# Ordering of the row-maximum pipeline on the Vector engine in a fused pre-norm attention and ternary-FFN layer

A Trainium2 kernel in raw Bass, reviewed for correctness before it was run.

## The reference

~~~python
import numpy as np
import jax
import jax.numpy as jnp
def _softmax(x, axis=-1):
    return jax.nn.softmax(x, axis=axis)
def _gelu(x):
    return jax.nn.gelu(x, approximate=True)
def _silu(x):
    return jax.nn.silu(x)
def _sigmoid(x):
    return jax.nn.sigmoid(x)
def _layernorm(x, axis=-1, eps=1e-05):
    m = jnp.mean(x, axis=axis, keepdims=True)
    v = jnp.var(x, axis=axis, keepdims=True)
    return (x - m) / jnp.sqrt(v + eps)
def _scatter_add(tgt, idx, src, axis=0):
    return tgt.at[idx].add(src)
def _segment_sum(src, seg, n):
    return jax.ops.segment_sum(src, seg, n)
kernel_name = 'mk_seq_preln_d1_jaxref_r8_f2b9a6'
def setup_inputs(seed: int=0):
    np.random.seed(seed)
    _w = jnp.asarray
    def _L0_attn_setup():
        import jax, jax.numpy as jnp
        import numpy as np
        D_MODEL = 256
        N_HEADS = 16
        N_KV = 4
        GROUP = N_HEADS // N_KV
        D_K = D_MODEL // N_HEADS
        D_V = D_MODEL // N_KV
        THETA = 10000.0
        Q_DIM = N_HEADS * D_K
        K_DIM = N_KV * D_K
        V_DIM = N_KV * D_V
        def _apply_rope(t, sin, cos):
            half = t.shape[-1] // 2
            x1, x2 = (t[..., :half], t[..., half:])
            rot = jnp.concatenate([-x2, x1], axis=-1)
            return t * cos + rot * sin
        key = jax.random.key(seed)
        k1, k2, k3 = jax.random.split(key, 3)
        x = jax.random.normal(k1, (2, 256, D_MODEL), dtype=jnp.float32)
        W_attn = jax.random.normal(k2, (D_MODEL, Q_DIM + K_DIM + V_DIM), dtype=jnp.float32) * 0.02
        W_out = jax.random.normal(k3, (N_HEADS * D_V, D_MODEL), dtype=jnp.float32) * 0.02
        b_out = jnp.zeros((D_MODEL,), dtype=jnp.float32)
        return {'x': x, 'W_attn': W_attn, 'W_out': W_out, 'b_out': b_out}
    _L0_attn_in = _L0_attn_setup()
    def _L0_ffn_setup():
        import jax, jax.numpy as jnp
        import numpy as np
        EPS = 1e-08
        def _quantize(w):
            gamma = jnp.mean(jnp.abs(w))
            return jnp.clip(jnp.round(w / (gamma + EPS)), -1.0, 1.0)
        def _bitlinear(x, w):
            return jnp.matmul(x, _quantize(w).T)
        key = jax.random.key(seed)
        k1, k2, k3, k4 = jax.random.split(key, 4)
        d, h = (256, 704)
        x = jax.random.normal(k1, (4, 256, d), dtype=jnp.float32)
        w1 = jax.random.normal(k2, (h, d), dtype=jnp.float32)
        w2 = jax.random.normal(k3, (h, d), dtype=jnp.float32)
        w3 = jax.random.normal(k4, (d, h), dtype=jnp.float32)
        return {'x': x, 'w1': w1, 'w2': w2, 'w3': w3}
    _L0_ffn_in = _L0_ffn_setup()
    _d = {'L0_attn_x': _L0_attn_in['x'], 'L0_attn_W_attn': _L0_attn_in['W_attn'], 'L0_attn_W_out': _L0_attn_in['W_out'], 'L0_attn_b_out': _L0_attn_in['b_out'], 'L0_ffn_w1': _L0_ffn_in['w1'], 'L0_ffn_w2': _L0_ffn_in['w2'], 'L0_ffn_w3': _L0_ffn_in['w3']}
    _x0 = _d['L0_attn_x']
    _d['L0_attn_x'] = jax.random.normal(jax.random.fold_in(jax.random.key(seed), 1), (1, 2048, 256), dtype=_x0.dtype)
    del _x0
    return _d
def reference(L0_attn_x, L0_attn_W_attn, L0_attn_W_out, L0_attn_b_out, L0_ffn_w1, L0_ffn_w2, L0_ffn_w3):
    def _L0_attn_ref(x, W_attn, W_out, b_out):
        import jax, jax.numpy as jnp
        import numpy as np
        D_MODEL = 256
        N_HEADS = 16
        N_KV = 4
        GROUP = N_HEADS // N_KV
        D_K = D_MODEL // N_HEADS
        D_V = D_MODEL // N_KV
        THETA = 10000.0
        Q_DIM = N_HEADS * D_K
        K_DIM = N_KV * D_K
        V_DIM = N_KV * D_V
        def _apply_rope(t, sin, cos):
            half = t.shape[-1] // 2
            x1, x2 = (t[..., :half], t[..., half:])
            rot = jnp.concatenate([-x2, x1], axis=-1)
            return t * cos + rot * sin
        B, L, _ = x.shape
        qkv = x @ W_attn
        q = qkv[..., :Q_DIM].reshape(B, L, N_HEADS, D_K).transpose(0, 2, 1, 3)
        k = qkv[..., Q_DIM:Q_DIM + K_DIM].reshape(B, L, N_KV, D_K).transpose(0, 2, 1, 3)
        v = qkv[..., Q_DIM + K_DIM:].reshape(B, L, N_KV, D_V).transpose(0, 2, 1, 3)
        inv_freq = 1.0 / THETA ** (jnp.arange(0, D_K, 2, dtype=jnp.float32) / D_K)
        freqs = jnp.arange(L, dtype=jnp.float32)[:, None] * inv_freq[None, :]
        ang = jnp.concatenate([freqs, freqs], axis=-1)
        sin, cos = (jnp.sin(ang), jnp.cos(ang))
        q = _apply_rope(q.astype(jnp.float32), sin, cos).astype(x.dtype)
        k = _apply_rope(k.astype(jnp.float32), sin, cos).astype(x.dtype)
        qg = q.reshape(B, N_KV, GROUP, L, D_K)
        scores = jnp.einsum('bkgqd,bkld->bkgql', qg, k) / D_K ** 0.5
        probs = jax.nn.softmax(scores, axis=-1)
        ctx = jnp.einsum('bkgql,bkle->bkgqe', probs, v)
        ctx = ctx.reshape(B, N_HEADS, L, D_V).transpose(0, 2, 1, 3).reshape(B, L, N_HEADS * D_V)
        return ctx @ W_out + b_out
    def _L0_ffn_ref(x, w1, w2, w3):
        import jax, jax.numpy as jnp
        import numpy as np
        EPS = 1e-08
        def _quantize(w):
            gamma = jnp.mean(jnp.abs(w))
            return jnp.clip(jnp.round(w / (gamma + EPS)), -1.0, 1.0)
        def _bitlinear(x, w):
            return jnp.matmul(x, _quantize(w).T)
        x1 = _bitlinear(x, w1)
        x2 = _bitlinear(x, w2)
        hidden = jax.nn.sigmoid(x1) * x2
        return _bitlinear(hidden, w3)
    x = L0_attn_x
    x = x + _L0_attn_ref(_layernorm(x, axis=-1), L0_attn_W_attn, L0_attn_W_out, L0_attn_b_out)
    x = x + _L0_ffn_ref(_layernorm(x, axis=-1), L0_ffn_w1, L0_ffn_w2, L0_ffn_w3)
    return x
_drawn_inputs = setup_inputs
def setup_inputs(seed=0):
    import zlib
    import numpy as np
    out = dict(_drawn_inputs(seed))
    spreads = {'L0_attn_b_out': (0.0, 0.304)}
    factors = {'L0_attn_W_attn': 6.77, 'L0_attn_W_out': 7.555}
    for name, (base, spread) in spreads.items():
        noise = np.random.default_rng([zlib.crc32(name.encode()), seed]).standard_normal(out[name].shape)
        drawn = base * np.exp(spread * noise) if base else spread * noise
        out[name] = jnp.asarray(drawn.astype(out[name].dtype))
    for name, factor in factors.items():
        out[name] = (out[name] * factor).astype(out[name].dtype)
    return out
~~~

## The kernel before

This version failed with a data race:

~~~text
RaceCondition: Single-core race (core 0)
WRITE(MX) without proper synchronization with prior op READ(MX) which is DVE instruction #181, but this WRITE is only synchronized with DVE instructions through #180.
Prior Instruction I-1070 : DVE TensorReduce wait:S[x_read]>=32 out=[dt.float32@NM_set:[[4, 128], [1, 4]]] in=[dt.float32@MX_set:[[16, 128], [4, 4], [1, 4]]] op=AluOpType.max axis=AxisListType.X negate=True  update:S[nm_d]++1
Current Instruction I-1074 : DVE TensorReduce wait:S[x_ready]>=33 out=[dt.float32@MX_set:[[16, 128], [1, 1]]] in=[dt.float32@PS_set+2048:[[4096, 128], [1, 512]]] op=AluOpType.max axis=AxisListType.X  update:S[x_read]++1
~~~

~~~python
import concourse.bass as bass
from concourse import mybir
from contextlib import ExitStack
import numpy as np
fp32 = mybir.dt.float32
bf16 = mybir.dt.bfloat16
fp16 = mybir.dt.float16
u32 = mybir.dt.uint32
ALU = mybir.AluOpType
ACT = mybir.ActivationFunctionType
AX = mybir.AxisListType
L, D = 2048, 256
NH, NKV, DK, DV = 16, 4, 16, 64
HF = DK // 2
FF = 704
P = 128
NT = L // P
NC = L // 512
DC = D // P
NB = NH * NC
STEPS = NT // 2
KROWS = 6 * DK
MROW = KROWS
QROWS = KROWS + 4
SHIFT = 8.3125
VW = 130
POOLW = 640
FCH = [(i * P, min(P, FF - i * P)) for i in range((FF + P - 1) // P)]
OC = NH * DV // P
LN_VAR = 2 * NT + 1
DCH_BEFORE_END = LN_VAR + 5 + 9 * NC + 5
LN2_VAR = DCH_BEFORE_END + 3 * NT + 1
PRW = 129
TERMS = [(0, 0), (0, 1), (1, 0), (1, 1), (0, 2), (2, 0)]
def layer(nc, x, w_qkv, w_out, b_out, w1t, w2t, w3t, cos_t, sin_t, ident, out):
    q_parts = nc.dram_tensor("q_parts", (3, 2, P, L), bf16, kind="Internal").ap()
    k_parts = nc.dram_tensor("k_parts", (3, 2, NKV * HF, L), bf16, kind="Internal").ap()
    ctx = ExitStack()
    with ctx:
        def sb(name, shape, dt):
            return ctx.enter_context(nc.sbuf_tensor(name, shape, dt))
        def sem(name):
            return ctx.enter_context(nc.semaphore(name))
        QC = sb("QC", [P, NB, 512], bf16)
        KA = sb("KA", [P, NKV * L], bf16)
        VP = sb("VP", [P, NT, NKV, VW], fp16)
        PF = sb("PF", [P, 4, 1024], fp32)
        PR = sb("PR", [P, 4, 1024], fp16)
        MX = sb("MX", [P, 4, 4], fp32)
        NM = sb("NM", [P, 4], fp32)
        R1 = sb("R1", [P, 4], fp32)
        MP = sb("MP", [P, 4, 4], bf16)
        EV = sb("EV", [P, 4, 129], fp32)
        CS = sb("CS", [P, 4, DV], fp32)
        RR = sb("RR", [P, 4], fp32)
        XS = sb("XS", [P, NT, D], fp32)
        WO = sb("WO", [P, OC, D], fp32)
        W1Q = sb("W1Q", [P, DC, FF], fp16)
        W2Q = sb("W2Q", [P, DC, FF], fp16)
        W3Q = sb("W3Q", [P, len(FCH), D], fp16)
        RW1 = sb("RW1", [P, DC * FF], fp32)
        RW2 = sb("RW2", [P, DC * FF], fp32)
        RW3 = sb("RW3", [P, len(FCH) * D], fp32)
        PT = sb("PT", [P, 2, 3, 3, 512], bf16)
        ID = sb("ID", [P, P], fp32)
        IDB = sb("IDB", [P, P], bf16)
        ONES = sb("ONES", [P, P], fp32)
        BO = sb("BO", [P, D], fp32)
        ST = sb("ST", [P, NT, 6], fp32)
        MV = sb("MV", [P, NT, 2], fp32)
        RS = sb("RS", [P, 6, NT], fp32)
        WS = sb("WS", [P, 16], fp32)
        SC = sb("SC", [P, 8], fp32)
        QCF = QC[:, :, :].rearrange("p b n -> p (b n)").bitcast(fp32)
        XN = QCF[:, 0:4096].rearrange("p (t n) -> p t n", t=NT)
        XNT = QCF[:, 4096:8192].rearrange("p (c t) -> p c t", c=DC)
        COS = QCF[:, 8192:10240]
        SIN = QCF[:, 10240:12288]
        RT = QCF[:, 12288:16384].rearrange("p (s n) -> p s n", n=512)
        WQ = PR[:, :, :].rearrange("p a b -> p (a b)").bitcast(fp32)[:, 0:1152].rearrange("p (c n) -> p c n", c=DC)
        VF = PF[:, :, :].rearrange("p a b -> p (a b)")
        QF = QC[:, :, :].rearrange("p b n -> p (b n)").bitcast(fp32).rearrange("p (b i e) -> p b i e", b=NB, i=4)
        CT = KA[:, :].bitcast(fp32).rearrange("p (r i c t) -> p r i c t", r=2, i=2, c=OC)
        X2 = PF[:, :, :].rearrange("p a b -> p (a b)").rearrange("p (t n) -> p t n", t=NT)
        T2H = PR[:, :, :].rearrange("p a b -> p (a b)").rearrange("p (c t) -> p c t", c=DC)
        T2L = KA[:, 4096:8192].bitcast(fp16).rearrange("p (c t) -> p c t", c=DC)
        HP = QCF[:, 0:6144].bitcast(fp16).rearrange("p (r q f t) -> p r q f t", r=2, q=2, f=len(FCH))
        SG = QCF[:, 8192:9216].rearrange("p (r t) -> p r t", r=2)
        HD = QCF[:, 9216:11264].rearrange("p (r t) -> p r t", r=4)
        PHI = PF[:, :, :].rearrange("p a b -> p (a b)").bitcast(bf16)\
            .rearrange("p (a b two) -> p a b two", a=4, two=2)[:, :, :, 1]
        KAT = KA[:, :]
        PS = ctx.enter_context(nc.psum_tensor("PS", [P, 8, 512], fp32))
        SCO = PS[:, 0:4, :]
        ACC = PS[:, 6:8, :].rearrange("p b (i n) -> p (b i) n", i=2)
        MT = PS[:, 4, :].bitcast(bf16)
        xin = [sem(f"xin{j}") for j in range(NC)]
        (wq_in, tab_in, id_in, bo_in, wo_in) = map(sem, ("wq_in", "tab_in", "id_in", "bo_in", "wo_in"))
        rw_in = [sem(f"rw_in{i}") for i in range(3)]
        (ones_set, idb_set, cst_set) = map(sem, ("ones_set", "idb_set", "cst_set"))
        dch = sem("dch")
        (std_a, xn_ready, tr_ready, xnt_a, xnt_d) = map(sem, ("std_a", "xn_ready", "tr_ready", "xnt_a", "xnt_d"))
        (k_ready, q_ready, v_ready, v_sb, roped, hi_a, rem_d, mid_a, low_d) = map(sem, (
            "k_ready", "q_ready", "v_ready", "v_sb", "roped", "hi_a", "rem_d", "mid_a", "low_d"))
        parts_out = [sem(f"parts_out{i}") for i in range(2)]
        (ops_in, k_ones, amax_d, aall_p, vscale, v_hi, vp_ready) = map(sem, (
            "ops_in", "k_ones", "amax_d", "aall_p", "vscale", "v_hi", "vp_ready"))
        (wabs, wsum, wgam, pch) = map(sem, ("wabs", "wsum", "wgam", "pch"))
        s_ready = sem("s_ready")
        e_done = sem("e_done")
        x_ready = sem("x_ready")
        x_read = sem("x_read")
        nm_d = sem("nm_d")
        mt_ready = sem("mt_ready")
        m_rows = sem("m_rows")
        r_pool = sem("r_pool")
        r_dve = sem("r_dve")
        pv_done = sem("pv_done")
        evac = sem("evac")
        norm_d = sem("norm_d")
        (ct_ready, ct_a, ct_d, y_ready, y_read, t2_ready, t2_hi, t2_lo) = map(sem, (
            "ct_ready", "ct_a", "ct_d", "y_ready", "y_read", "t2_ready", "t2_hi", "t2_lo"))
        (x2_ready, std2_a, g_ready, sig_a, hid_d, hh_a, hl_d, o_ready, o_sb, o_out) = map(sem, (
            "x2_ready", "std2_a", "g_ready", "sig_a", "hid_d", "hh_a", "hl_d", "o_ready", "o_sb", "o_out"))
        block = ctx.enter_context(nc.Block())
        def kv_of(b):
            return b // (NB // NKV)
        def max_tiles(s):
            return [(1 if s < 2 else 2, (2 * s + 12) % 16 + n) for n in range(2)]
        def context_half(eng, copy, done, m, i, hp):
            eng.wait_ge(ct_ready, m + 1)
            if m >= 2 and hp == 0:
                eng.wait_ge(y_ready, 2 * (m - 1))
            copy(CT[64 * hp:64 * hp + 64, m % 2, i, :, :].rearrange("p (b c) t -> p b (c t)", b=2),
                 PS[64 * i:64 * i + 64, 2 * hp:2 * hp + 2, :]).then_inc(done, 1)
        @block.sync
        def _(sp):
            sp.dma_start(ID[:], ident).then_inc(id_in, 16)
            for j in range(NC):
                sp.dma_start(XS[:, 4 * j:4 * j + 4, :],
                             x[j * 512:(j + 1) * 512, :].rearrange("(t p) d -> p t d", p=P)).then_inc(xin[j], 16)
            sp.dma_start(WQ, w_qkv.rearrange("(c p) n -> p c n", p=P)).then_inc(wq_in, 16)
            sp.dma_start(COS, cos_t).then_inc(tab_in, 16)
            sp.dma_start(SIN, sin_t).then_inc(tab_in, 16)
            sp.dma_start(RW1[:, :].rearrange("p (c n) -> p c n", c=DC),
                         w1t.rearrange("(c p) n -> p c n", p=P)).then_inc(rw_in[0], 16)
            sp.dma_start(RW2[:, :].rearrange("p (c n) -> p c n", c=DC),
                         w2t.rearrange("(c p) n -> p c n", p=P)).then_inc(rw_in[1], 16)
            nf = FF // P
            sp.dma_start(RW3[:, 0:nf * D].rearrange("p (c n) -> p c n", c=nf),
                         w3t[0:nf * P, :].rearrange("(c p) n -> p c n", p=P)).then_inc(rw_in[2], 16)
            sp.dma_start(RW3[0:FF - nf * P, nf * D:], w3t[nf * P:, :]).then_inc(rw_in[2], 16)
            sp.dma_start(BO[:], b_out.partition_broadcast(P)).then_inc(bo_in, 16)
            sp.dma_start(WO[:, :, :], w_out.rearrange("(c p) n -> p c n", p=P)).then_inc(wo_in, 16)
            for i in range(3 * NC):
                j, t = divmod(i, 3)
                tok = slice(j * 512, (j + 1) * 512)
                sp.wait_ge(low_d, i + 1)
                if t == 0:
                    for h in range(2):
                        sp.dma_start(k_parts[:, h, :, tok].rearrange("q r n -> r q n"),
                                     PT[32 * h:32 * h + 32, j % 2, 0, :, :]).then_inc(parts_out[j % 2], 16)
                else:
                    sp.dma_start(q_parts[:, t - 1, :, tok].rearrange("q r n -> r q n"),
                                 PT[:, j % 2, t, :, :]).then_inc(parts_out[j % 2], 16)
            sp.wait_ge(parts_out[0], 128)
            sp.wait_ge(parts_out[1], 128)
            for g, (qp, kp) in enumerate(TERMS):
                for h in range(2):
                    r = 2 * HF * g + HF * h
                    sp.dma_start(KA[r:r + HF, :].rearrange("f (k t) -> f k t", k=NKV),
                                 k_parts[kp, h, :, :].rearrange("(k f) t -> f k t", f=HF)).then_inc(ops_in, 16)
                    sp.dma_start(QC[r:r + HF, :, :].rearrange("f (a b) n -> f a (b n)", a=NH),
                                 q_parts[qp, h, :, :].rearrange("(a f) t -> f a t", f=HF)).then_inc(ops_in, 16)
            for n in range(NT):
                sp.wait_ge(o_sb, n + 1)
                sp.dma_start(out[n * P:(n + 1) * P, :], XS[:, n, :]).then_inc(o_out, 16)
            sp.wait_ge(o_out, 16 * NT)
        @block.gpsimd
        def _(pool):
            nc.gpsimd.memset(RW3[64:128, (FF // P) * D:], 0.0).then_inc(pch, 1)
            pool.wait_ge(pch, 1)
            nc.gpsimd.memset(KA[MROW:MROW + 4, :], 1.0).then_inc(k_ones, 1)
            pool.wait_ge(k_ones, 1)
            nc.gpsimd.memset(ONES[:], 1.0).then_inc(ones_set, 1)
            nc.gpsimd.memset(VP[:, :, :, DV:DV + 1], 1.0).then_inc(cst_set, 1)
            nc.gpsimd.memset(MP[:, :, 3:4], SHIFT).then_inc(cst_set, 1)
            pool.wait_ge(amax_d, 1)
            nc.gpsimd.partition_all_reduce(SC[:, 1:2], SC[:, 0:1], P, bass.bass_isa.ReduceOp.max).then_inc(aall_p, 1)
            pool.wait_ge(wgam, 1)
            done = 1
            for i, (raw, q) in enumerate(((RW1, W1Q), (RW2, W2Q), (RW3, W3Q))):
                g = WS[:, 12 + i:13 + i]
                nc.gpsimd.tensor_scalar(raw[:, :], raw[:, :], g, -1.0, ALU.mult, ALU.max).then_inc(pch, 1)
                done += 1
                pool.wait_ge(pch, done)
                nc.gpsimd.tensor_scalar(raw[:, :], raw[:, :], 1.0, 12582912.0, ALU.min, ALU.add).then_inc(pch, 1)
                done += 1
                pool.wait_ge(pch, done)
                nc.gpsimd.tensor_scalar(q[:, :, :].rearrange("p c n -> p (c n)"), raw[:, :], -12582912.0, None,
                                        ALU.add).then_inc(pch, 1)
                done += 1
            pool.wait_ge(pch, done)
            def pool_block(b, first=False):
                for s in range(STEPS):
                    t = 8 * b + s
                    pool.wait_ge(e_done, t + 1)
                    if not (first and s < 4):
                        pool.wait_ge(pv_done, t - 3)
                    nc.gpsimd.tensor_tensor(PR[:, s % 4, 0:POOLW], PF[:, s % 4, 0:POOLW], PHI[:, s % 4, 0:POOLW],
                                            ALU.subtract).then_inc(r_pool, 1)
            pool_block(0, first=True)
            with pool.Fori(1, NB - 2) as b:
                pool_block(b)
            pool_block(NB - 2)
            pool_block(NB - 1)
        @block.scalar
        def _(act):
            act.wait_ge(dch, LN_VAR)
            nc.scalar.activation(RS[:, 1, :], RS[:, 0, :], ACT.Sqrt).then_inc(std_a, 1)
            for j in range(NC):
                act.wait_ge(tr_ready, j + 1)
                nc.scalar.copy(XNT[:, 0, j * 512:(j + 1) * 512], PS[:, 2 * j, :]).then_inc(xnt_a, 1)
            w_abs = (W1Q, W2Q, W3Q)
            for i, raw in enumerate((RW1, RW2, RW3)):
                act.wait_ge(rw_in[i], 16 if i < 2 else 32)
                if i == 2:
                    act.wait_ge(pch, 1)
                nc.scalar.activation(w_abs[i][:, :, :].rearrange("p c n -> p (c n)").bitcast(bf16), raw[:, :], ACT.Abs, accum_out=WS[:, i:i + 1]).then_inc(wabs, 1)
            def hi(i):
                j, t = divmod(i, 3)
                rows = 64 if t == 0 else P
                act.wait_ge(roped, i + 1)
                if i >= 6:
                    act.wait_ge(parts_out[j % 2], 64 * (j // 2))
                nc.scalar.copy(PT[0:rows, j % 2, t, 0, :], RT[0:rows, 2 + i % 3, :]).then_inc(hi_a, 1)
            def mid(i):
                j, t = divmod(i, 3)
                rows = 64 if t == 0 else P
                act.wait_ge(rem_d, i + 1)
                nc.scalar.copy(PT[0:rows, j % 2, t, 1, :], RT[0:rows, 5 + i % 3, :]).then_inc(mid_a, 1)
            for i in range(3 * NC + 1):
                if i < 3 * NC:
                    hi(i)
                if i >= 1:
                    mid(i - 1)
                if i < 3 * NC and i % 3 == 1:
                    for n in (2 * (i // 3), 2 * (i // 3) + 1):
                        act.wait_ge(v_ready, n + 1)
                        nc.scalar.copy(VF[:, n * 512:(n + 1) * 512], PS[:, 6 + n % 2, :]).then_inc(v_sb, 1)
            act.wait_ge(vscale, 1)
            nc.scalar.activation(VP[:, :, :, 0:DV].rearrange("p t k e -> p (t k) e"),
                                 VF.rearrange("p (a e) -> p a e", e=DV), ACT.Copy, scale=SC[:, 5:6]).then_inc(v_hi, 1)
            def take_out(b):
                act.wait_ge(pv_done, 8 * b + 8)
                nc.scalar.copy(EV[:, :, :], ACC[:, :, 0:129]).then_inc(evac, 1)
            def act_block(b, first=False):
                for s in range(STEPS):
                    t = 8 * b + s
                    act.wait_ge(s_ready, t + 1)
                    if not (first and s < 4):
                        act.wait_ge(pv_done, t - 3)
                    nc.scalar.activation(PF[:, s % 4, :].rearrange("p (k n) -> p k n", k=2),
                                         SCO[:, 2 * (s % 2):2 * (s % 2) + 2, :], ACT.Exp).then_inc(e_done, 1)
                    if s == 1 and not first:
                        take_out(b - 1)
            act.wait_ge(vp_ready, 1)
            act_block(0, first=True)
            with act.Fori(1, NB - 2) as b:
                act_block(b)
            act_block(NB - 2)
            act_block(NB - 1)
            take_out(NB - 1)
            for n in range(2 * (NT // 2)):
                context_half(act, nc.scalar.copy, ct_a, n // 2, 0, n % 2)
            act.wait_ge(dch, LN2_VAR)
            nc.scalar.activation(RS[:, 1, :], RS[:, 0, :], ACT.Sqrt).then_inc(std2_a, 1)
            for i in range(2 * NC):
                act.wait_ge(t2_ready, i + 1)
                nc.scalar.copy(T2H[:, i % 2, (i // 2) * 512:(i // 2) * 512 + 512], PS[:, i, :]).then_inc(t2_hi, 1)
            def hidden_hi(i):
                j, f = divmod(i, len(FCH))
                act.wait_ge(hid_d, i + 1)
                if j >= 2:
                    act.wait_ge(o_ready, 4 * (j - 1))
                rows = FCH[f][1]
                nc.scalar.copy(HP[0:rows, j % 2, 0, f, :], HD[0:rows, i % 4, :]).then_inc(hh_a, 1)
            NG = NC * len(FCH)
            for i in range(NG + 1):
                if i < NG:
                    rows = FCH[i % len(FCH)][1]
                    act.wait_ge(g_ready, i + 1)
                    if i >= 2:
                        act.wait_ge(hid_d, i - 1)
                    nc.scalar.activation(SG[0:rows, i % 2, :], PS[0:rows, 2 * (i % 3), :],
                                         ACT.Sigmoid).then_inc(sig_a, 1)
                if i >= 1:
                    hidden_hi(i - 1)
        @block.vector
        def _(dve):
            count = [0]
            def step(ins):
                ins.then_inc(dch, 1)
                count[0] += 1
                return count[0]
            def need(n):
                dve.wait_ge(dch, n)
            def rstd(std, mark):
                n = step(nc.vector.tensor_scalar(RS[:, 0, :], MV[:, :, 1], 1e-5, None, ALU.add))
                assert n == mark, n
                dve.wait_ge(std, 1)
                need(step(nc.vector.reciprocal(RS[:, 2, :], RS[:, 1, :])))
                need(step(nc.vector.tensor_tensor(RS[:, 3, :], RS[:, 2, :], RS[:, 2, :], ALU.mult)))
                need(step(nc.vector.tensor_tensor(RS[:, 4, :], RS[:, 3, :], RS[:, 0, :], ALU.mult)))
                need(step(nc.vector.tensor_scalar(RS[:, 3, :], RS[:, 4, :], -0.5, 1.5, ALU.mult, ALU.add)))
                need(step(nc.vector.tensor_tensor(RS[:, 5, :], RS[:, 2, :], RS[:, 3, :], ALU.mult)))
            for n in range(NT):
                if n % 4 == 0:
                    dve.wait_ge(xin[n // 4], 16)
                last = step(nc.vector.bn_stats(ST[:, n, :], XS[:, n, :]))
                if n >= 1:
                    need(last - 1 if n == 1 else last - 2)
                    step(nc.vector.bn_aggr(MV[:, n - 1, :], ST[:, n - 1, :]))
            need(count[0] - 1)
            need(step(nc.vector.bn_aggr(MV[:, NT - 1, :], ST[:, NT - 1, :])))
            rstd(std_a, LN_VAR)
            for n in range(NT):
                nc.vector.tensor_scalar(XN[:, n, :], XS[:, n, :], MV[:, n, 0:1], RS[:, 5, n:n + 1],
                                        ALU.subtract, ALU.mult).then_inc(xn_ready, 1)
            dve.wait_ge(id_in, 16)
            nc.vector.tensor_copy(IDB[:], ID[:]).then_inc(idb_set, 1)
            for j in range(NC):
                dve.wait_ge(tr_ready, j + 1)
                nc.vector.tensor_copy(XNT[:, 1, j * 512:(j + 1) * 512], PS[:, 2 * j + 1, :]).then_inc(xnt_d, 1)
            def rope(i):
                j, t = divmod(i, 3)
                tok = slice(j * 512, (j + 1) * 512)
                if i >= 3:
                    dve.wait_ge(hi_a, i - 2)
                    dve.wait_ge(rem_d, i - 2)
                if t == 0:
                    dve.wait_ge(k_ready, j + 1)
                    kp = PS[:, 4 + j % 2, :]
                    n = []
                    for o, a, tab in ((0, 0, COS), (32, 32, COS)):
                        n.append(step(nc.vector.tensor_tensor(RT[o:o + 32, 0, :], kp[a:a + 32, :],
                                                              tab[a:a + 32, tok], ALU.mult)))
                    for o, a, tab in ((0, 32, SIN), (32, 0, SIN)):
                        n.append(step(nc.vector.tensor_tensor(RT[o:o + 32, 1, :], kp[a:a + 32, :],
                                                              tab[a:a + 32, tok], ALU.mult)))
                    need(n[-1])
                    step(nc.vector.tensor_tensor(RT[0:32, 2 + i % 3, :], RT[0:32, 0, :], RT[0:32, 1, :], ALU.subtract))
                    nc.vector.tensor_tensor(RT[32:64, 2 + i % 3, :], RT[32:64, 0, :], RT[32:64, 1, :],
                                            ALU.add).then_inc(roped, 1)
                else:
                    dve.wait_ge(q_ready, j + 1)
                    qa, qb = PS[:, j % 2, :], PS[:, 2 + j % 2, :]
                    if t == 2:
                        qa, qb = qb, qa
                    step(nc.vector.tensor_tensor(RT[:, 0, :], qa, COS[:, tok], ALU.mult))
                    need(step(nc.vector.tensor_tensor(RT[:, 1, :], qb, SIN[:, tok], ALU.mult)))
                    nc.vector.tensor_tensor(RT[:, 2 + i % 3, :], RT[:, 0, :], RT[:, 1, :],
                                            ALU.subtract if t == 1 else ALU.add).then_inc(roped, 1)
            def remainder(i):
                j, t = divmod(i, 3)
                rows = 64 if t == 0 else P
                dve.wait_ge(hi_a, i + 1)
                if i >= 3:
                    dve.wait_ge(low_d, i - 2)
                nc.vector.tensor_tensor(RT[0:rows, 5 + i % 3, :], RT[0:rows, 2 + i % 3, :],
                                        PT[0:rows, j % 2, t, 0, :], ALU.subtract).then_inc(rem_d, 1)
            def low(i):
                j, t = divmod(i, 3)
                rows = 64 if t == 0 else P
                dve.wait_ge(mid_a, i + 1)
                nc.vector.tensor_tensor(PT[0:rows, j % 2, t, 2, :], RT[0:rows, 5 + i % 3, :],
                                        PT[0:rows, j % 2, t, 1, :], ALU.subtract).then_inc(low_d, 1)
            dve.wait_ge(tab_in, 32)
            for i in range(3 * NC + 2):
                if i < 3 * NC:
                    dve.wait_ge(roped, i) if i else None
                    rope(i)
                if 1 <= i <= 3 * NC:
                    remainder(i - 1)
                if i >= 2:
                    low(i - 2)
            dve.wait_ge(v_sb, 8)
            nc.vector.tensor_reduce(SC[:, 0:1], VF, AX.X, ALU.max, apply_absolute_value=True).then_inc(amax_d, 1)
            dve.wait_ge(wsum, 1)
            need(step(nc.vector.tensor_scalar(WS[:, 8:11], PS[:, 5, 0:3], 1.0 / (D * FF), 1e-8, ALU.mult, ALU.add)))
            nc.vector.reciprocal(WS[:, 12:15], WS[:, 8:11]).then_inc(wgam, 1)
            dve.wait_ge(aall_p, 1)
            need(step(nc.vector.tensor_scalar(SC[:, 2:3].bitcast(u32), SC[:, 1:2].bitcast(u32), 0x7f800000, None,
                                              ALU.bitwise_and)))
            need(step(nc.vector.tensor_scalar(SC[:, 3:4], SC[:, 2:3], 2.0 ** -100, 2.0 ** 126, ALU.max, ALU.min)))
            need(step(nc.vector.reciprocal(SC[:, 4:5], SC[:, 3:4])))
            step(nc.vector.tensor_scalar(SC[:, 6:7], SC[:, 3:4], 2.0 ** -13, None, ALU.mult))
            nc.vector.tensor_scalar(SC[:, 5:6], SC[:, 4:5], 2.0 ** 13, None, ALU.mult).then_inc(vscale, 1)
            dve.wait_ge(v_hi, 1)
            dve.wait_ge(vscale, 1)
            nc.vector.scalar_tensor_tensor(out=VP[:, :, :, DV + 1:VW - 1].rearrange("p t k e -> p (t k) e"),
                                           in0=VF.rearrange("p (a e) -> p a e", e=DV), scalar=SC[:, 5:6],
                                           in1=VP[:, :, :, 0:DV].rearrange("p t k e -> p (t k) e"),
                                           op0=ALU.mult, op1=ALU.subtract).then_inc(vp_ready, 1)
            def maximum(b, u):
                dve.wait_ge(x_ready, 16 * b + u + 1)
                nc.vector.tensor_reduce(MX[:, u // 4, u % 4:u % 4 + 1], PS[:, 4 + u % 2, :], AX.X,
                                        ALU.max).then_inc(x_read, 1)
            def split_max(b, k):
                if k == 0:
                    dve.wait_ge(x_read, 16 * b + 16)
                    ins = nc.vector.tensor_reduce(NM[:, :], MX[:, :, :], AX.X, ALU.max, negate=True)
                else:
                    dve.wait_ge(nm_d, 5 * b + k)
                    ins = (None,
                           lambda: nc.vector.tensor_copy(MP[:, :, 0], NM[:, :]),
                           lambda: nc.vector.tensor_tensor(R1[:, :], NM[:, :], MP[:, :, 0], ALU.subtract),
                           lambda: nc.vector.tensor_copy(MP[:, :, 1], R1[:, :]),
                           lambda: nc.vector.tensor_tensor(MP[:, :, 2], R1[:, :], MP[:, :, 1], ALU.subtract))[k]()
                ins.then_inc(nm_d, 1)
            def max_rows(b):
                dve.wait_ge(mt_ready, b + 1)
                nc.vector.tensor_copy(QC[MROW:MROW + 4, bass.ds(b, 1), :].rearrange("p o n -> p (o n)"),
                                      MT[MROW:MROW + 4, 0:512]).then_inc(m_rows, 1)
            def normalise(b, k):
                if k == 0:
                    dve.wait_ge(evac, b + 1)
                    ins = nc.vector.reciprocal(RR[:, :], EV[:, :, DV])
                elif k == 1:
                    ins = nc.vector.tensor_tensor(CS[:, :, :], EV[:, :, 0:DV], EV[:, :, DV + 1:129], ALU.add)
                else:
                    dve.wait_ge(norm_d, 3 * b + 2)
                    rr = RR[:, :].rearrange("p (i o) -> p i o", o=1).to_broadcast([P, 4, DV])
                    ins = nc.vector.scalar_tensor_tensor(
                        out=QF[:, bass.ds(b, 1), :, :].rearrange("p o i e -> p (o i) e"), in0=CS[:, :, :],
                        scalar=SC[:, 6:7], in1=rr, op0=ALU.mult, op1=ALU.mult)
                ins.then_inc(norm_d, 1)
            def dve_block(b, first=False, ahead=2):
                for s in range(STEPS):
                    t = 8 * b + s
                    dve.wait_ge(e_done, t + 1)
                    if not (first and s < 4):
                        dve.wait_ge(pv_done, t - 3)
                    nc.vector.tensor_tensor(PR[:, s % 4, POOLW:], PF[:, s % 4, POOLW:], PHI[:, s % 4, POOLW:],
                                            ALU.subtract).then_inc(r_dve, 1)
                    for n, (d, u) in enumerate(max_tiles(s)):
                        if d <= ahead:
                            maximum(b + d, u)
                        if ahead >= 1 and (s, n) in ((1, 1), (2, 0), (2, 1), (3, 0), (3, 1)):
                            split_max(b + 1, 2 * s + n - 3)
                    if s == 4 and ahead >= 1:
                        max_rows(b + 1)
                    if not first and s in (2, 3, 4):
                        normalise(b - 1, s - 2)
            for u in range(16):
                maximum(0, u)
            for k in range(5):
                split_max(0, k)
            max_rows(0)
            for u in range(12):
                maximum(1, u)
            dve_block(0, first=True)
            with dve.Fori(1, NB - 2) as b:
                dve_block(b)
            dve_block(NB - 2, ahead=1)
            dve_block(NB - 1, ahead=0)
            for k in range(3):
                normalise(NB - 1, k)
            count_before = count[0]
            assert count_before == DCH_BEFORE_END, count_before
            dve.wait_ge(bo_in, 16)
            for hp in range(2):
                context_half(dve, nc.vector.tensor_copy, ct_d, 0, 1, hp)
            for n in range(NT):
                if n % 2 == 0 and n < NT - 2:
                    for hp in range(2):
                        context_half(dve, nc.vector.tensor_copy, ct_d, n // 2 + 1, 1, hp)
                dve.wait_ge(y_ready, n + 1)
                nc.vector.tensor_tensor(XS[:, n, :], XS[:, n, :], PS[:, 4 + n % 2, 0:D], ALU.add).then_inc(y_read, 1)
                dve.wait_ge(y_read, n + 1)
                need(step(nc.vector.tensor_tensor(XS[:, n, :], XS[:, n, :], BO[:, :], ALU.add)))
                need(step(nc.vector.bn_stats(ST[:, n, :], XS[:, n, :])))
                step(nc.vector.bn_aggr(MV[:, n, :], ST[:, n, :]))
            need(count[0])
            rstd(std2_a, LN2_VAR)
            for n in range(NT):
                nc.vector.tensor_scalar(X2[:, n, :], XS[:, n, :], MV[:, n, 0:1], RS[:, 5, n:n + 1],
                                        ALU.subtract, ALU.mult).then_inc(x2_ready, 1)
            for i in range(2 * NC):
                dve.wait_ge(t2_hi, i + 1)
                tok = slice((i // 2) * 512, (i // 2) * 512 + 512)
                nc.vector.tensor_tensor(T2L[:, i % 2, tok], PS[:, i, :], T2H[:, i % 2, tok],
                                        ALU.subtract).then_inc(t2_lo, 1)
            NG = NC * len(FCH)
            def hidden_lo(i):
                j, f = divmod(i, len(FCH))
                rows = FCH[f][1]
                dve.wait_ge(hh_a, i + 1)
                nc.vector.tensor_tensor(HP[0:rows, j % 2, 1, f, :], HD[0:rows, i % 4, :], HP[0:rows, j % 2, 0, f, :],
                                        ALU.subtract).then_inc(hl_d, 1)
            def results(j):
                for i in range(4):
                    n = 4 * j + i
                    dve.wait_ge(o_ready, n + 1)
                    nc.vector.tensor_tensor(XS[:, n, :], XS[:, n, :], PS[:, 6 + n % 2, 0:D], ALU.add).then_inc(o_sb, 1)
            for i in range(NG):
                rows = FCH[i % len(FCH)][1]
                dve.wait_ge(sig_a, i + 1)
                if i >= 4:
                    dve.wait_ge(hl_d, i - 3)
                nc.vector.tensor_tensor(HD[0:rows, i % 4, :], SG[0:rows, i % 2, :], PS[0:rows, 2 * (i % 3) + 1, :],
                                        ALU.mult).then_inc(hid_d, 1)
                if i >= 1:
                    hidden_lo(i - 1)
                if i % len(FCH) == len(FCH) - 1 and i >= len(FCH):
                    results(i // len(FCH) - 1)
            hidden_lo(NG - 1)
            results(NC - 1)
        @block.tensor
        def _(pe):
            pe.wait_ge(id_in, 16)
            for j in range(NC):
                for i in range(4):
                    n = 4 * j + i
                    pe.wait_ge(xn_ready, n + 1)
                    for c in range(DC):
                        last = nc.tensor.transpose(PS[:, 2 * j + c, i * P:(i + 1) * P], XN[:, n, c * P:(c + 1) * P],
                                                   ID[:])
                last.then_inc(tr_ready, 1)
            pe.wait_ge(wq_in, 16)
            pe.wait_ge(xnt_a, NC)
            pe.wait_ge(xnt_d, NC)
            for j in range(NC):
                tok = slice(j * 512, (j + 1) * 512)
                if j >= 2:
                    pe.wait_ge(roped, 3 * (j - 2) + 3)
                for name, bank, col, width in (("k", 4 + j % 2, 0, 64), ("a", j % 2, 64, P), ("b", 2 + j % 2, 192, P)):
                    for c in range(DC):
                        last = nc.tensor.matmul(PS[0:width, bank, :], WQ[:, c, col:col + width], XNT[:, c, tok],
                                                start=c == 0, stop=c == DC - 1)
                    if name == "k":
                        last.then_inc(k_ready, 1)
                last.then_inc(q_ready, 1)
                for n in range(2):
                    if j >= 1:
                        pe.wait_ge(v_sb, 2 * (j - 1) + n + 1)
                    for i in range(2):
                        tt = 4 * j + 2 * n + i
                        for c in range(DC):
                            last = nc.tensor.matmul(PS[:, 6 + n, i * D:(i + 1) * D], XNT[:, c, tt * P:(tt + 1) * P],
                                                    WQ[:, c, 320:576], start=c == 0, stop=c == DC - 1)
                    last.then_inc(v_ready, 1)
            pe.wait_ge(ones_set, 1)
            pe.wait_ge(wabs, 3)
            pe.wait_ge(roped, 3 * NC)
            nc.tensor.matmul(PS[:, 5, 0:3], ONES[:], WS[:, 0:3], start=True, stop=True).then_inc(wsum, 1)
            def max_tile(b, u):
                i, c = divmod(u, 4)
                if not (isinstance(b, int) and b == 0 and u < 2):
                    pe.wait_ge(x_read, 16 * b + u - 1)
                nc.tensor.matmul(PS[:, 4 + u % 2, :],
                                 QC[0:KROWS, bass.ds(b, 1), i * P:(i + 1) * P].rearrange("p o n -> p (o n)"),
                                 KA[0:KROWS, bass.ds(kv_of(b) * L + c * 512, 512)],
                                 start=True, stop=True).then_inc(x_ready, 1)
            def max_transposes(b):
                pe.wait_ge(nm_d, 5 * b + 5)
                for i in range(4):
                    last = nc.tensor.transpose(MT[MROW:MROW + 4, i * P:(i + 1) * P], MP[:, i, :], IDB[:])
                last.then_inc(mt_ready, 1)
            def scores(b, s):
                for k in range(2):
                    last = nc.tensor.matmul(SCO[:, 2 * (s % 2) + k, :],
                                            KA[0:QROWS, bass.ds(kv_of(b) * L + (2 * s + k) * P, P)],
                                            QC[0:QROWS, bass.ds(b, 1), :].rearrange("p o n -> p (o n)"),
                                            start=True, stop=True)
                last.then_inc(s_ready, 1)
            def product(b, s, k):
                for i in range(4):
                    col = k * 512 + i * P
                    for w, (p, cols) in enumerate(((PHI, 129), (PR, PRW))):
                        last = nc.tensor.matmul(
                            ACC[:, i, 0:cols], p[:, s % 4, col:col + P],
                            VP[:, 2 * s + k, bass.ds(kv_of(b), 1), 0:cols].rearrange("p o e -> p (o e)"),
                            start=(s == 0 and k == 0 and i % 2 == 0 and w == 0),
                            stop=(s == STEPS - 1 and k == 1 and w == 1), skip_group_check=True)
                return last
            def pe_block(b, first=False, ahead=2):
                for s in range(STEPS):
                    t = 8 * b + s
                    if s < STEPS - 2 or ahead >= 1:
                        pe.wait_ge(e_done, t + 1)
                        if s < STEPS - 2:
                            scores(b, s + 2)
                        else:
                            if s == STEPS - 2:
                                pe.wait_ge(m_rows, b + 2)
                            scores(b + 1, s - (STEPS - 2))
                    for n, (d, u) in enumerate(max_tiles(s)):
                        if d <= ahead:
                            if s == 5 and n == 0:
                                pe.wait_ge(m_rows, b + 2)
                            max_tile(b + d, u)
                    if s == 0 and not first:
                        pe.wait_ge(evac, b)
                    pe.wait_ge(r_pool, t + 1)
                    product(b, s, 0)
                    if s == 4 and ahead >= 1:
                        if ahead >= 2:
                            pe.wait_ge(x_read, 16 * (b + 2) + 5)
                        max_transposes(b + 1)
                    pe.wait_ge(r_dve, t + 1)
                    product(b, s, 1).then_inc(pv_done, 1)
            pe.wait_ge(ops_in, 16 * 24)
            pe.wait_ge(k_ones, 1)
            pe.wait_ge(idb_set, 1)
            pe.wait_ge(cst_set, 2)
            pe.wait_ge(wgam, 1)
            for u in range(16):
                max_tile(0, u)
            pe.wait_ge(x_read, 16)
            max_transposes(0)
            pe.wait_ge(m_rows, 1)
            for u in range(12):
                max_tile(1, u)
                if u in (0, 6):
                    scores(0, u // 6)
            pe.wait_ge(vp_ready, 1)
            pe_block(0, first=True)
            with pe.Fori(1, NB - 2) as b:
                pe_block(b)
            pe_block(NB - 2, ahead=1)
            pe_block(NB - 1, ahead=0)
            def turn(m):
                if m >= 1:
                    pe.wait_ge(ct_a, 2 * m)
                    pe.wait_ge(ct_d, 2 * m)
                for h in range(NH):
                    hp, c = h % 2, h // 2
                    last = nc.tensor.transpose(
                        PS[:, 2 * hp + c // 4, (c % 4) * P:(c % 4 + 1) * P],
                        QF[:, h * NC + m // 2, 2 * (m % 2):2 * (m % 2) + 2, :].rearrange("p i e -> p (i e)"), ID[:])
                last.then_inc(ct_ready, 1)
            def project(n):
                if n % 2 == 0:
                    pe.wait_ge(ct_a, n + 2)
                    pe.wait_ge(ct_d, n + 2)
                if n >= 2:
                    pe.wait_ge(y_read, n - 1)
                for c in range(OC):
                    last = nc.tensor.matmul(PS[:, 4 + n % 2, 0:D], CT[:, n // 2 % 2, n % 2, c, :], WO[:, c, :],
                                            start=c == 0, stop=c == OC - 1)
                last.then_inc(y_ready, 1)
            pe.wait_ge(norm_d, 3 * NB)
            pe.wait_ge(wo_in, 16)
            turn(0)
            for m in range(NT // 2):
                if m + 1 < NT // 2:
                    turn(m + 1)
                project(2 * m)
                project(2 * m + 1)
            pe.wait_ge(y_read, NT)
            for j in range(NC):
                for i in range(4):
                    n = 4 * j + i
                    pe.wait_ge(x2_ready, n + 1)
                    for c in range(DC):
                        last = nc.tensor.transpose(PS[:, 2 * j + c, i * P:(i + 1) * P], X2[:, n, c * P:(c + 1) * P],
                                                   ID[:])
                        if i == 3:
                            last.then_inc(t2_ready, 1)
            pe.wait_ge(t2_lo, 2 * NC)
            def up(i):
                j, f = divmod(i, len(FCH))
                h0, rows = FCH[f]
                tok = slice(j * 512, (j + 1) * 512)
                if i >= 3:
                    pe.wait_ge(hid_d, i - 2)
                for w, wq in enumerate((W1Q, W2Q)):
                    for c in range(DC):
                        for k, part in enumerate((T2H, T2L)):
                            last = nc.tensor.matmul(PS[0:rows, 2 * (i % 3) + w, :], wq[:, c, h0:h0 + rows],
                                                    part[:, c, tok], start=(c == 0 and k == 0),
                                                    stop=(c == DC - 1 and k == 1))
                last.then_inc(g_ready, 1)
            def down(j):
                pe.wait_ge(hl_d, (j + 1) * len(FCH))
                for i in range(4):
                    n = 4 * j + i
                    if n >= 2:
                        pe.wait_ge(o_sb, n - 1)
                    for f, (_, rows) in enumerate(FCH):
                        for k in range(2):
                            last = nc.tensor.matmul(PS[:, 6 + n % 2, 0:D], HP[0:rows, j % 2, k, f, i * P:(i + 1) * P],
                                                    W3Q[0:rows, f, :], start=(f == 0 and k == 0),
                                                    stop=(f == len(FCH) - 1 and k == 1))
                    last.then_inc(o_ready, 1)
            pe.wait_ge(pch, 10)
            for j in range(NC):
                for f in range(len(FCH)):
                    up(j * len(FCH) + f)
                if j >= 1:
                    down(j - 1)
            down(NC - 1)
def kernel(**inputs):
    import concourse.bacc as bacc
    from concourse.bass_utils import run_bass_kernel_spmd
    def arr(name):
        return np.ascontiguousarray(inputs["L0_" + name])
    w = arr("attn_W_attn")
    qd, kd = NH * DK, NKV * DK
    qcols = np.arange(qd).reshape(NH, 2, HF)
    kcols = qd + np.arange(kd).reshape(NKV, 2, HF)
    order = np.concatenate([kcols[:, 0].ravel(), kcols[:, 1].ravel(), qcols[:, 0].ravel(), qcols[:, 1].ravel(),
                            np.arange(qd + kd, w.shape[1])])
    inv = (np.float32(1.0) / np.float32(10000.0) ** (np.arange(0, DK, 2, dtype=np.float32) / np.float32(DK)))
    ang = inv.astype(np.float32)[:, None] * np.arange(L, dtype=np.float32)[None, :]
    half = np.float32(DK ** -0.25)
    arrays = {
        "x": arr("attn_x").reshape(L, D),
        "w_qkv": np.ascontiguousarray(w[:, order]),
        "w_out": arr("attn_W_out"),
        "b_out": arr("attn_b_out").reshape(1, D),
        "w1t": np.ascontiguousarray(arr("ffn_w1").T),
        "w2t": np.ascontiguousarray(arr("ffn_w2").T),
        "w3t": np.ascontiguousarray(arr("ffn_w3").T),
        "cos_t": np.tile(np.cos(ang) * half, (P // HF, 1)),
        "sin_t": np.tile(np.sin(ang) * half, (P // HF, 1)),
        "ident": np.eye(P, dtype=np.float32),
    }
    nc = bacc.Bacc("TRN2", target_bir_lowering=False, num_devices=1)
    args = [nc.dram_tensor(n + "_dram", a.shape, fp32, kind="ExternalInput").ap() for n, a in arrays.items()]
    out = nc.dram_tensor("out_dram", (L, D), fp32, kind="ExternalOutput").ap()
    layer(nc, *args, out)
    r = run_bass_kernel_spmd(nc, [{n + "_dram": a for n, a in arrays.items()}], core_ids=[0])
    return r.results[0]["out_dram"].reshape(1, L, D)
~~~

## The change

The layer computes attention row maxima up to two blocks ahead of the exponentials. The maxima collect in the single buffer `MX`, which `split_max` reduces to a negated maximum and splits into three bf16 rows. The change makes the first maximum of each block wait until the previous block's reduction of `MX` has finished. That lets the next block reuse `MX` without a second copy.

~~~diff
--- before.py
+++ after.py
@@ -403,8 +403,10 @@
                                            in1=VP[:, :, :, 0:DV].rearrange("p t k e -> p (t k) e"),
                                            op0=ALU.mult, op1=ALU.subtract).then_inc(vp_ready, 1)
             def maximum(b, u):
                 dve.wait_ge(x_ready, 16 * b + u + 1)
+                if u == 0 and not (isinstance(b, int) and b == 0):
+                    dve.wait_ge(nm_d, 5 * b - 4)
                 nc.vector.tensor_reduce(MX[:, u // 4, u % 4:u % 4 + 1], PS[:, 4 + u % 2, :], AX.X,
                                         ALU.max).then_inc(x_read, 1)
             def split_max(b, k):
                 if k == 0:
~~~

## The check

The check is the build for the chip, then a run in the instruction-level simulator with its race detector on. The run must end, and the outputs must be finite and agree with the reference within bounds. The ways it can end:

A. it passes
B. a data race: two accesses to the same memory (SBUF, PSUM or DRAM) that nothing orders, a PSUM bank conflict among them
C. a semaphore race: a wait that different increments can meet, or an increment or clear that is not ordered with a wait and can change what the wait sees
D. deadlock or hang: instructions wait on each other for ever, whether the build finds the cycle, the simulator stops, or the run times out
E. NaN or inf turns up in an output or on the way
F. wrong values: finite, but they differ from the reference by more than the check allows
G. a read of memory that was never written or still holds another tile's data, or an access out of bounds
H. the build refuses the kernel: no space, an operand or instruction that the hardware rules do not allow, or a check of the builder such as low-precision accumulation
I. the chip stops the program with an error

## The review, before the run

**MX, the buffer of the report.** `maximum(b, u)` writes one cell and `split_max(b, 0)` reads all sixteen. In `dve_block(b)`, `split_max(b + 1, 0)` is issued at s=1, n=1, and `maximum(b + 2, 0)` at s=2, n=0.
- The new wait is `nm_d >= 5 * b - 4`. For block b+2 that is 5(b+1)+1, exactly the count after `split_max(b + 1, 0)`. In the reported case, block 2 waits for 6.
- The prologue's block 1 waits for 1. Block 0 is exempt and has no earlier reader.
- Cells u=1..15 follow u=0 on the same queue, so they inherit the order.
- Writes of one cell in successive blocks are ordered by `x_read >= 16 * b + 16` inside `split_max`.
- The awaited increment comes from an earlier instruction of the same queue, so the wait cannot deadlock. Only DVE increments `nm_d`, so no other increment can satisfy it.
- Under `Fori` the expression has the same form as `16 * b + u - 1`, which already builds.

Same-queue order alone is not enough here: both instructions of the reported race are on DVE. The other reused DVE buffers therefore need checking.

**NM, R1, MP.** NM is rewritten after step 3 of the previous block has waited for step 2. R1 is rewritten at k=2, behind `nm_d >= 5b+2`, which covers the old k=4. MP's reader on PE is closed by `mt_ready` in `max_rows`, one block earlier.

**RR, CS, EV.** `normalise(b, 0)` overwrites RR after `normalise(b-1, 2)` read it. The DVE wait on `pv_done` at s=2 reaches PE's wait on `r_dve` for step 8b+6, which follows the old read at step 8b+4. CS is covered the same way. The next EV write waits for `pv_done` 8b+8, hence for a DVE instruction after both reads. The final `normalise(NB - 1, k)` is covered through `evac`.

**Banks 4 and 5.** A max tile waits for tile u-2 to be read. Transposes into bank 4 at s=4 wait for `16 * (b + 2) + 5`, so tile u=4 has been read. Tile u=6 waits for `m_rows >= b + 2`. With `ahead=1`, the `nm_d` wait covers the last tile.

**Banks 0–3, 6 and 7.** Score banks wait for `e_done`. PE waits for `evac` before restarting ACC. Starting only even i clears each bank once, so odd i overwrites as intended (the Trainium skill, "PSUM — Partial Sum Buffer").

**PF and PR.** Four slots are guarded by `pv_done >= t - 3`. PE waits for both `r_pool` and `r_dve`, so all readers are covered.

**Progress.** A max tile on PE at step s needs maxima from step s-1 only. `evac` for block b-1 needs scores 0 and 1 of block b, which are issued at steps 6 and 7 of block b-1. At s=4, DVE reads u=4 before it waits for `mt_ready`, as PE requires. The last two blocks drop the lookahead consistently on both engines.

**Projection.** CT alternates two halves. Reuse waits for `y_ready >= 2 * (m - 1)`, exactly both projections of m-2. ACT and DVE read different 64-partition halves, so different quadrants.

**FFN.** `up` waits for `hid_d >= i - 2`, SG for i-1, HD for `hl_d >= i - 3`, and HP for `o_ready >= 4 * (j - 1)`. Each matches its reuse distance. `results(0)` at i=11 releases `down(0)`, so no cycle forms. T2L overlays CT half r=1, last read by projections 14 and 15, which have finished by then.

**Initialisation and numerics.** Padding rows of RW3 are zeroed, and column 129 of VP is never read. Exponentials are bounded by exp(8.3125), about 4075, so the fp16 remainder is safe. Q, K, V and activations are split with remainders. Ternary rounding uses a reciprocal instead of a division, so a weight exactly at a threshold could flip, but this is improbable.

Least trust: the transitive order of reuse in the loop (RR, CS, EV), which rests on a path through PE rather than a direct wait. The counts above close it.

Chances: A 86%, B 6%, C 1%, D 2%, E 0.5%, F 3%, G 0.5%, H 0.7%, I 0.3%.

Forecast: A

## The result

The version passed the check.

## Why

**What decides it.** The version before stopped on one race, and the version after differs only by one wait and passes. The missing order on `MX` was therefore the reported fault, and no second fault lay behind it that this check could see.

**The pair in the report.** The writer waits for `S[x_ready]>=33`, which is 16·2+0+1, so it is `maximum(2, 0)`. The reader waits for `S[x_read]>=32`, which is 16·1+16, so it is `split_max(1, 0)`. Inside `dve_block(0)` the reader is issued at s=1, n=1 and the writer at s=2, n=0.

The waits in between did not reach the reader. The tile behind `x_ready` 33 is issued after `pe.wait_ge(x_read, 16 * b + u - 1)`, which gives 31 and stops at `maximum(1, 14)`. The `pv_done` wait is skipped at steps 0 to 3 of the first block. In later blocks it asks for 8b-1, which reaches back only into block b-1.

**Why one wait at u=0 is enough.** For block 2, `dve.wait_ge(nm_d, 5 * b - 4)` asks for 6. Block 0 gives five increments and `split_max(1, 0)` gives the sixth. For a looped block b+2 it asks for 5b+6, which is five increments for each of blocks 0..b and one more.

Cell u=1 was already covered. In code order `split_max(b + 1, 1)` follows `maximum(b + 2, 0)` and waits for the same count, so only the first cell was exposed. In the prologue the wait for 1 was already met by the wait in `split_max(0, 1)`.

**Small slips (not run).**
- With `5 * b - 5` the wait would be met once block b-2's split was done. The race would remain.
- With `5 * b - 3` the order in the Vector queue is `maximum(b + 2, 0)` first and `split_max(b + 1, 1)` after it. The first would wait for the increment of the second, so the queue would hang.

**Other reused buffers.** The race detector appears to count a wait on one DVE instruction as covering the earlier ones as well: its message speaks of "synchronized with DVE instructions through #180".
- `RR` and `CS`: `normalise(b, 0)` waits for `evac` b+1. ACT gives that after `act.wait_ge(pv_done, 8 * b + 8)`, and PE gives the last of those after `r_dve` 8b+8. That DVE instruction is at step 8b+7, and the old read was at step 8b+4.
- `NM`: it is read at k=1 and k=2, and k=3 waits for 5b+3, which covers both before the next block rewrites it.
- Bank 4: `pe.wait_ge(x_read, 16 * (b + 2) + 5)` covers the read of tile u=4 before the transposes, and `m_rows` b+2 covers the copy before tile u=6.

**What the evidence does not settle.** The earlier run stopped at its first race, so it does not show whether the old order would ever have given wrong values. The pass does not show the numeric margin or the time the new wait costs. It also does not show which of the other guards are needed.

## On a chip

The Trainium skill, "ScalarE: Activation LUTs", says that the chip evaluates `Exp`, `Sigmoid` and `Sqrt` from tables generated to error budgets of 400, 40 and 65536 ULP. Nothing shown says whether the simulator uses those tables or how much of the tolerance the pass left, so the numeric margin on a chip is open.

## The review in hindsight

The forecast was right. The deciding step was to work the wait out for the reported pair: 5(b+1)+1 is "exactly the count after `split_max(b + 1, 0)`", with 6 for block 2. The review then checked that the awaited increment comes from an earlier instruction of the same queue, which rules out a hang at that wait.

It also did not stop at `MX`. It noted that queue order alone is not enough on this engine and traced the reuse of `NM`, `R1`, `MP`, `RR`, `CS` and `EV`, each with a path of waits. The place it trusted least, the path through PE for `RR`, `CS` and `EV`, did hold.

For `RR` it used the `pv_done` wait at s=2, which reaches step 8b+6. The `evac` wait in `normalise` itself reaches step 8b+7 and is the plainer guard. That is a matter of economy, not an error.

## What to carry to other kernels

When a buffer is refilled for a later block by the same engine that reduced the earlier one, look for a wait that covers the reducing read. Program order on the Vector queue did not satisfy the race detector here, and a bank guard two tiles behind did not reach the read either. When such a wait is added, count the semaphore to the exact increment of that read. Then check in code order that the increment comes before the waiter on the same queue.
